# A change to a kernel

A Trainium2 kernel in raw Bass. Each change is traced through the code before it is run; then its result is given, and at the end why.

## The inputs

From the reference program:

~~~python
kernel_name = 'mk_adj_resnorm_d1_adj_r2_f45fdc'
_drawn_inputs = setup_inputs
def setup_inputs(seed: int=0):
    np.random.seed(seed)
    _w = jnp.asarray
    def _rec_inputs():
        import jax
        import jax.numpy as jnp
        _gk = jax.random.key(seed)
        x = -0.0002928 + 1 * jax.random.normal(jax.random.fold_in(_gk, 1), (16, 512, 256), jnp.float32)
        _w = (1.0 + jnp.arange(512, dtype=jnp.float32)) ** (-0.5)
        _w = _w / _w.mean()
        _pij = jnp.clip(0.015625 * _w[:, None] * _w[None, :], 0.0, 1.0)
        _a = jax.random.uniform(jax.random.fold_in(_gk, 2), (16, 512, 512)) < _pij
        adj = _a.astype(jnp.int32)
        return (x, adj)
    x, adj = _rec_inputs()
    def _L0_gnn_setup():
        import jax, jax.numpy as jnp
        import numpy as np
        L = 3
        D = 256
        B, N = (8, 512)
        EPS = 1e-05
        def layernorm(x, gamma, beta):
            mu = jnp.mean(x, axis=-1, keepdims=True)
            var = jnp.var(x, axis=-1, keepdims=True)
            return (x - mu) * jax.lax.rsqrt(var + EPS) * gamma + beta
        key = jax.random.key(seed)
        ks = jax.random.split(key, 12)
        s = 1.0 / np.sqrt(D)
        node_features = jax.random.normal(ks[0], (B, N, D), dtype=jnp.float32)
        adjacency_matrix = jax.random.randint(ks[1], (B, N, N), 0, 2, dtype=jnp.int32)
        return {'node_features': node_features, 'adjacency_matrix': adjacency_matrix, 'attn_w': jax.random.normal(ks[2], (L, 2 * D), dtype=jnp.float32) * (1.0 / np.sqrt(2 * D)), 'attn_b': jax.random.normal(ks[3], (L,), dtype=jnp.float32) * 0.01, 'W1': jax.random.normal(ks[4], (L, D, 4 * D), dtype=jnp.float32) * s, 'b1': jnp.zeros((L, 4 * D), dtype=jnp.float32), 'W2': jax.random.normal(ks[5], (L, 4 * D, D), dtype=jnp.float32) * (1.0 / np.sqrt(4 * D)), 'b2': jnp.zeros((L, D), dtype=jnp.float32), 'g1': jnp.ones((L, D), dtype=jnp.float32), 'beta1': jnp.zeros((L, D), dtype=jnp.float32), 'g2': jnp.ones((L, D), dtype=jnp.float32), 'beta2': jnp.zeros((L, D), dtype=jnp.float32)}
    _L0_gnn_all = _L0_gnn_setup()
    _L0_gnn_in = {k: v for k, v in _L0_gnn_all.items() if k in ('attn_w', 'attn_b', 'W1', 'b1', 'W2', 'b2', 'g1', 'beta1', 'g2', 'beta2')}
    del _L0_gnn_all
    return {'x': x, 'adj': adj, 'L0_gnn_attn_w': _L0_gnn_in['attn_w'], 'L0_gnn_attn_b': _L0_gnn_in['attn_b'], 'L0_gnn_W1': _L0_gnn_in['W1'], 'L0_gnn_b1': _L0_gnn_in['b1'], 'L0_gnn_W2': _L0_gnn_in['W2'], 'L0_gnn_b2': _L0_gnn_in['b2'], 'L0_gnn_g1': _L0_gnn_in['g1'], 'L0_gnn_beta1': _L0_gnn_in['beta1'], 'L0_gnn_g2': _L0_gnn_in['g2'], 'L0_gnn_beta2': _L0_gnn_in['beta2']}
def setup_inputs(seed=0):
    import zlib
    import numpy as np
    out = dict(_drawn_inputs(seed))
    spreads = {'L0_gnn_b1': (0.0, 0.1),
     'L0_gnn_b2': (0.0, 0.1),
     'L0_gnn_g1': (1.0, 0.2),
     'L0_gnn_beta1': (0.0, 0.1),
     'L0_gnn_g2': (1.0, 0.2),
     'L0_gnn_beta2': (0.0, 0.1)}
    factors = {'L0_gnn_attn_b': 64.0}
    for name, (base, spread) in spreads.items():
        noise = np.random.default_rng([zlib.crc32(name.encode()), seed]).standard_normal(out[name].shape)
        drawn = base * np.exp(spread * noise) if base else spread * noise
        out[name] = jnp.asarray(drawn.astype(out[name].dtype))
    for name, factor in factors.items():
        out[name] = (out[name] * factor).astype(out[name].dtype)
    return out
~~~

## The kernel

This version passes the check below.

~~~python
from contextlib import ExitStack
import concourse.bass as bass
from concourse import mybir
ALU = mybir.AluOpType
ACT = mybir.ActivationFunctionType
F32 = mybir.dt.float32
F32R = mybir.dt.float32r
BF16 = mybir.dt.bfloat16
I32 = mybir.dt.int32
P = 128
EPS = 1e-5
SLOPE = 0.2
BIG = 1e30
LOWEST = -3e38
UNIT = 16
F1_BANKS = 3
G_RING = 4
POOL_LO = (6, 7)
def steps(done, of):
    assert UNIT % of == 0
    return done * (UNIT // of)
class Unit:
    def __init__(self, layer, graph16, graphs):
        self.layer, self.graph16, self.graphs = layer, graph16, graphs
        self.at = graph16 + layer * graphs * UNIT
    def has_before(self, n=1):
        return not isinstance(self.at, int) or self.at >= n * UNIT
    def first_of_layer(self):
        return isinstance(self.graph16, int) and self.graph16 == 0
    def is_first(self):
        return isinstance(self.at, int) and self.at == 0
def gnn_program(nc, x, adj, attn_w, attn_b, w1, b1, w2, b2, g1, beta1, g2, beta2, out):
    B, N, D = x.shape
    L, _, F = w1.shape
    NT = N // P
    DT = D // P
    FT = F // P
    NP = NT // 2
    assert NT == 4 and 2 * D == 512 and N == 512 and UNIT % FT == 0
    x_mid = nc.dram_tensor("x_mid", [(L - 1) * B * P, NT * D], F32)
    x_rows = x.rearrange("b n d -> (b n) d")
    out_rows = out.rearrange("b n d -> (b n) d")
    adj_rows = adj.rearrange("b i j -> (b i) j")
    def node_rows(flat, first):
        return flat[bass.ds(first, N), :].rearrange("(t p) d -> p t d", p=P)
    with ExitStack() as ctx:
        def sb(name, shape, dt=F32):
            return ctx.enter_context(nc.sbuf_tensor(name, shape, dt))
        def psum(name):
            return ctx.enter_context(nc.psum_tensor(name, [P, 512], F32))
        def sem(name):
            return ctx.enter_context(nc.semaphore(name))
        ident = sb("ident", [P, P])
        eye_int = sb("eye_int", [P, P], I32)
        eps_t = sb("eps_t", [P, NT])
        neg_half = sb("neg_half", [P, NT])
        neg_one = sb("neg_one", [P, NT])
        attn_w_bc = sb("attn_w_bc", [P, L, 2, D])
        attn_b_bc = sb("attn_b_bc", [P, L])
        g1_bc = sb("g1_bc", [P, L, D])
        beta1_bc = sb("beta1_bc", [P, L, D])
        b2_bc = sb("b2_bc", [P, L, D])
        g2_bc = sb("g2_bc", [P, L, D])
        beta2_bc = sb("beta2_bc", [P, L, D])
        b1_col = sb("b1_col", [P, L, FT])
        w_stage = sb("w_stage", [P, DT * F])
        w1_hi = sb("w1_hi", [P, DT, F], F32R)
        w1_lo = sb("w1_lo", [P, DT, F], F32R)
        w2_hi = sb("w2_hi", [P, FT, D], F32R)
        w2_lo = sb("w2_lo", [P, FT, D], F32R)
        adj_t = sb("adj_t", [P, NT, N], I32)
        no_edge = sb("no_edge", [P, NT, N], BF16)
        x_t = sb("x_t", [P, NT, D])
        x_hi = sb("x_hi", [P, NT, D], F32R)
        x_lo = sb("x_lo", [P, NT, D], F32R)
        dot_junk = sb("dot_junk", [P, 4, D], BF16)
        s_i = sb("s_i", [P, NT])
        s_j = sb("s_j", [P, NT])
        row_max = sb("row_max", [P, NT])
        top = sb("top", [P, NT])
        top_leaky = sb("top_leaky", [P, NT])
        shift_pos = sb("shift_pos", [P, NT])
        shift_neg = sb("shift_neg", [P, NT])
        score = sb("score", [P, NT, N])
        prob = sb("prob", [P, NT, N])
        denom = sb("denom", [P, NT])
        x_res = sb("x_res", [P, NT, D])
        recip = sb("recip", [P, NT])
        pt_hi = sb("pt_hi", [P, NT, N], F32R)
        pt_lo = sb("pt_lo", [P, NT, N], F32R)
        y1 = sb("y1", [P, NT, D])
        stats1 = sb("stats1", [P, NT, 6])
        mv1 = sb("mv1", [P, NT, 2])
        var1 = sb("var1", [P, NT])
        rstd1 = sb("rstd1", [P, NT])
        h = sb("h", [P, NT, D])
        ht_hi = sb("ht_hi", [P, DT, N], F32R)
        ht_lo = sb("ht_lo", [P, DT, N], F32R)
        h_b2 = sb("h_b2", [P, NT, D])
        hid = sb("hid", [P, G_RING, N])
        hid_hi = sb("hid_hi", [P, FT, N], F32R)
        hid_lo = sb("hid_lo", [P, FT, N], F32R)
        y2 = sb("y2", [P, NT, D])
        stats2 = sb("stats2", [P, NT, 6])
        mv2 = sb("mv2", [P, NT, 2])
        var2 = sb("var2", [P, NT])
        rstd2 = sb("rstd2", [P, NT])
        mr2 = sb("mr2", [P, NT])
        nmr2 = sb("nmr2", [P, NT])
        x_new = sb("x_new", [P, NT, D])
        x_first = sb("x_first", [P, NT, D])
        stats3 = sb("stats3", [P, NT, 6])
        mv3 = sb("mv3", [P, NT, 2])
        var3 = sb("var3", [P, NT])
        rstd3 = sb("rstd3", [P, NT])
        mr3 = sb("mr3", [P, NT])
        nmr3 = sb("nmr3", [P, NT])
        ps_hid = [psum(f"ps_hid{i}") for i in range(F1_BANKS)]
        ps_turn = [psum(f"ps_turn{i}") for i in range(2)]
        ps_acc = [psum(f"ps_acc{i}") for i in range(NP)]
        ps_sj = psum("ps_sj")
        params_in = sem("params_in")
        consts_set = sem("consts_set")
        ident_set = sem("ident_set")
        w_in = sem("w_in")
        w_hi_set = sem("w_hi_set")
        w_lo_set = sem("w_lo_set")
        adj_in = sem("adj_in")
        x_in = sem("x_in")
        x_res_in = sem("x_res_in")
        x_first_in = sem("x_first_in")
        stored = sem("stored")
        diag_set = sem("diag_set")
        masked = sem("masked")
        dotted = sem("dotted")
        spread = sem("spread")
        scored = sem("scored")
        shifted = sem("shifted")
        exped = sem("exped")
        prob_set = sem("prob_set")
        x_hi_set = sem("x_hi_set")
        x_lo_set = sem("x_lo_set")
        turned = sem("turned")
        pt_hi_set = sem("pt_hi_set")
        pt_lo_set = sem("pt_lo_set")
        recip_set = sem("recip_set")
        agg_done = sem("agg_done")
        y1_set = sem("y1_set")
        moments1 = sem("moments1")
        rstd1_set = sem("rstd1_set")
        centered1 = sem("centered1")
        h_set = sem("h_set")
        h_turned = sem("h_turned")
        ht_hi_set = sem("ht_hi_set")
        ht_lo_set = sem("ht_lo_set")
        h_b2_set = sem("h_b2_set")
        hid_done = sem("hid_done")
        hid_set = sem("hid_set")
        hid_hi_set = sem("hid_hi_set")
        hid_lo_vec = sem("hid_lo_vec")
        hid_lo_pool = sem("hid_lo_pool")
        ff_done = sem("ff_done")
        y2_set = sem("y2_set")
        moments2 = sem("moments2")
        rstd2_set = sem("rstd2_set")
        normed2 = sem("normed2")
        scaled2 = sem("scaled2")
        x_new_set = sem("x_new_set")
        y3_set = sem("y3_set")
        moments3 = sem("moments3")
        rstd3_set = sem("rstd3_set")
        normed3 = sem("normed3")
        VEC_LO = [k for k in range(FT) if k not in POOL_LO]
        N_PARAMS = 8
        def last(u):
            return u.layer == L - 1
        def at_last(u):
            return u.graph16
        def slots(eng, slot):
            def unit(i):
                return Unit(i // B, i % B * UNIT, B) if 0 <= i < L * B else None
            def peeled(i):
                slot(unit(i - 1), unit(i), unit(i + 1), unit(i + 2))
            peeled(-2)
            peeled(-1)
            for layer in range(L):
                first = 2 if layer == 0 else 1
                for graph in range(first):
                    peeled(layer * B + graph)
                with eng.Fori(first, B - 2) as graph:
                    slot(*(Unit(layer, (graph + k) * UNIT, B) for k in (-1, 0, 1, 2)))
                peeled(layer * B + B - 2)
                peeled(layer * B + B - 1)
            peeled(L * B)
        block = ctx.enter_context(nc.Block())
        @block.sync
        def _(sp):
            def load_weights(n):
                if n:
                    sp.wait_ge(w_hi_set, n)
                    sp.wait_ge(w_lo_set, n)
                layer, second = divmod(n, 2)
                w, k = (w2, FT) if second else (w1, DT)
                sp.dma_start(w_stage[:, :].rearrange("p (k f) -> p k f", k=k),
                             w[layer].rearrange("(k p) f -> p k f", p=P)).then_inc(w_in, 16)
            def known(value):
                return value if isinstance(value, int) else sp.snap(sp.to_reg(value))
            def source_of_x(u):
                if u.layer == 0:
                    return node_rows(x_rows, known(u.graph16 * (N // UNIT))), None
                here = known(u.graph16 * (P // UNIT) + (u.layer - 1) * B * P)
                return x_mid[bass.ds(here, P), :], known(u.at + UNIT - B * UNIT)
            def load_x(tile, source, layer_before, signal):
                if layer_before is not None:
                    sp.wait_ge(stored, layer_before)
                    sp.dma_start(tile[:, :, :].rearrange("p t d -> p (t d)"), source).then_inc(signal, 16)
                else:
                    sp.dma_start(tile[:, :, :], source).then_inc(signal, 16)
            def load_prepare(u):
                source, layer_before = source_of_x(u)
                adj_source = node_rows(adj_rows, known(u.graph16 * (N // UNIT)))
                at = known(u.at)
                if u.has_before():
                    sp.wait_ge(masked, at)
                sp.dma_start(adj_t[:, :, :], adj_source).then_inc(adj_in, 16)
                if u.has_before():
                    sp.wait_ge(dotted, at)
                    sp.wait_ge(x_lo_set, at)
                load_x(x_t, source, layer_before, x_in)
            def load_residual(u):
                source, layer_before = source_of_x(u)
                at = known(u.at)
                if u.has_before():
                    sp.wait_ge(y1_set, at)
                load_x(x_res, source, layer_before, x_res_in)
            def load_first(u):
                source = node_rows(x_rows, known(u.graph16 * (N // UNIT)))
                at = known(at_last(u))
                if not u.first_of_layer():
                    sp.wait_ge(y3_set, at)
                sp.dma_start(x_first[:, :, :], source).then_inc(x_first_in, 16)
            def store(u):
                at = known(u.at)
                if last(u):
                    ready, full = normed3, known(at_last(u) + UNIT)
                    target = node_rows(out_rows, known(u.graph16 * (N // UNIT)))
                    tile = x_new[:, :, :]
                else:
                    ready, full = x_new_set, known(u.at + UNIT)
                    target = x_mid[bass.ds(known(u.graph16 * (P // UNIT) + u.layer * B * P), P), :]
                    tile = x_new[:, :, :].rearrange("p t d -> p (t d)")
                if u.has_before():
                    sp.wait_ge(stored, at)
                sp.wait_ge(ready, full)
                sp.dma_start(target, tile).then_inc(stored, 16)
            load_prepare(Unit(0, 0, B))
            sp.dma_start(attn_w_bc[:, :, :, :].rearrange("p l s d -> p (l s d)"),
                         attn_w.rearrange("l s -> (l s)").partition_broadcast(P)).then_inc(params_in, 16)
            sp.dma_start(attn_b_bc[:, :], attn_b.partition_broadcast(P)).then_inc(params_in, 16)
            load_weights(0)
            for tile, param in ((g1_bc, g1), (beta1_bc, beta1), (b2_bc, b2), (g2_bc, g2), (beta2_bc, beta2)):
                sp.dma_start(tile[:, :, :].rearrange("p l d -> p (l d)"),
                             param.rearrange("l d -> (l d)").partition_broadcast(P)).then_inc(params_in, 16)
            with nc.allow_non_contiguous_dma(reason="b1 by partition, once"):
                sp.dma_start(b1_col[:, :, :], b1.rearrange("l (k p) -> p l k", p=P)).then_inc(params_in, 16)
            def slot(prev, u, v, w):
                if w and not w.is_first():
                    load_prepare(w)
                if v and v.is_first():
                    load_weights(1)
                if v:
                    load_residual(v)
                if prev and last(prev):
                    load_first(prev)
                if prev:
                    store(prev)
                if u and u.first_of_layer() and u.layer > 0:
                    load_weights(2 * u.layer + 1)
                if u and u.first_of_layer() and u.layer + 1 < L:
                    load_weights(2 * u.layer + 2)
            slots(sp, slot)
            sp.wait_ge(stored, L * B * UNIT)
        @block.gpsimd
        def _(pool):
            tt = nc.gpsimd.tensor_tensor
            def weight_lo(n):
                hi, lo = (w2_hi, w2_lo) if n % 2 else (w1_hi, w1_lo)
                k = FT if n % 2 else DT
                pool.wait_ge(w_hi_set, n + 1)
                tt(lo[:, :, :], w_stage[:, :].rearrange("p (k f) -> p k f", k=k), hi[:, :, :],
                   ALU.subtract).then_inc(w_lo_set, 1)
            def self_loops(u):
                for t in range(NT):
                    if t == 0:
                        pool.wait_ge(adj_in, u.at + UNIT)
                    blk = adj_t[:, t, t * P:(t + 1) * P]
                    tt(blk, blk, eye_int[:, :], ALU.add).then_inc(diag_set, steps(1, NT))
            def split_x(u):
                pool.wait_ge(x_hi_set, u.at + UNIT)
                tt(x_lo[:, :, :], x_t[:, :, :], x_hi[:, :, :], ALU.subtract).then_inc(x_lo_set, UNIT)
            def rstd_of(u_at, pair, moments, mv, var, rstd, signal, of):
                s = slice(2 * pair, 2 * pair + 2)
                pool.wait_ge(moments, u_at + steps(4 * pair + 4, 8))
                tt(var[:, s], mv[:, s, 1], eps_t[:, s], ALU.add).then_inc(signal, steps(1, of))
                pool.wait_ge(signal, u_at + steps((pair * of) // 2 + 1, of))
                tt(rstd[:, s], var[:, s], neg_half[:, s], ALU.pow).then_inc(signal, steps(1, of))
            def offset_of(u_at, pair, mv, rstd, mr, nmr, signal):
                s = slice(2 * pair, 2 * pair + 2)
                pool.wait_ge(signal, u_at + steps(4 * pair + 2, 8))
                tt(mr[:, s], mv[:, s, 0], rstd[:, s], ALU.mult).then_inc(signal, steps(1, 8))
                pool.wait_ge(signal, u_at + steps(4 * pair + 3, 8))
                tt(nmr[:, s], mr[:, s], neg_one[:, s], ALU.mult).then_inc(signal, steps(1, 8))
            def add_b2(u):
                if u.has_before():
                    pool.wait_ge(y2_set, u.at)
                for t in range(NT):
                    pool.wait_ge(h_set, u.at + steps(t + 1, NT))
                    tt(h_b2[:, t, :], h[:, t, :], b2_bc[:, u.layer, :], ALU.add).then_inc(h_b2_set, steps(1, NT))
            def affine2(u):
                for t in range(NT):
                    pool.wait_ge(normed2, u.at + steps(t + 1, NT))
                    tt(x_new[:, t, :], x_new[:, t, :], g2_bc[:, u.layer, :], ALU.mult)\
                        .then_inc(scaled2, steps(1, NT))
                for t in range(NT):
                    pool.wait_ge(scaled2, u.at + steps(t + 1, NT))
                    tt(x_new[:, t, :], x_new[:, t, :], beta2_bc[:, u.layer, :], ALU.add)\
                        .then_inc(x_new_set, steps(1, NT))
            def hidden_lo(u, n):
                k = POOL_LO[n]
                if n == 0 and u.has_before():
                    pool.wait_ge(ff_done, u.at)
                pool.wait_ge(hid_hi_set, u.at + steps(k + 1, FT))
                tt(hid_lo[:, k, :], hid[:, k % G_RING, :], hid_hi[:, k, :], ALU.subtract)\
                    .then_inc(hid_lo_pool, steps(1, len(POOL_LO)))
            nc.gpsimd.memset(ident[:, :], 0.0).then_inc(ident_set, 1)
            nc.gpsimd.memset(eye_int[:, :], 0).then_inc(ident_set, 1)
            nc.gpsimd.memset(eps_t[:, :], EPS).then_inc(consts_set, 1)
            nc.gpsimd.memset(neg_half[:, :], -0.5).then_inc(consts_set, 1)
            nc.gpsimd.memset(neg_one[:, :], -1.0).then_inc(consts_set, 1)
            pool.wait_ge(ident_set, 2)
            nc.gpsimd.affine_select(out=ident[:, :], in_=ident[:, :], compare_op=ALU.not_equal, fill=1.0,
                                    base=0, pattern=[[-1, P]], channel_multiplier=1).then_inc(ident_set, 1)
            pool.wait_ge(ident_set, 3)
            nc.gpsimd.tensor_copy(eye_int[:, :], ident[:, :]).then_inc(ident_set, 1)
            pool.wait_ge(ident_set, 4)
            pool.wait_ge(consts_set, 3)
            pool.wait_ge(params_in, 16 * N_PARAMS)
            def slot(prev, u, v, w):
                if prev:
                    rstd_of(prev.at, 0, moments2, mv2, var2, rstd2, rstd2_set, 8)
                    offset_of(prev.at, 0, mv2, rstd2, mr2, nmr2, rstd2_set)
                if w:
                    self_loops(w)
                if prev:
                    rstd_of(prev.at, 1, moments2, mv2, var2, rstd2, rstd2_set, 8)
                    offset_of(prev.at, 1, mv2, rstd2, mr2, nmr2, rstd2_set)
                    affine2(prev)
                if u:
                    add_b2(u)
                if prev and last(prev):
                    for pair in range(NP):
                        rstd_of(at_last(prev), pair, moments3, mv3, var3, rstd3, rstd3_set, 8)
                        offset_of(at_last(prev), pair, mv3, rstd3, mr3, nmr3, rstd3_set)
                if v and v.is_first():
                    weight_lo(0)
                if v:
                    rstd_of(v.at, 0, moments1, mv1, var1, rstd1, rstd1_set, 4)
                if u and u.first_of_layer() and u.layer > 0:
                    weight_lo(2 * u.layer + 1)
                if u:
                    for n in range(len(POOL_LO)):
                        hidden_lo(u, n)
                if v:
                    rstd_of(v.at, 1, moments1, mv1, var1, rstd1, rstd1_set, 4)
                if v and v.is_first():
                    weight_lo(1)
                if w:
                    split_x(w)
                if v and v.first_of_layer() and v.layer > 0:
                    weight_lo(2 * v.layer)
            slots(pool, slot)
        @block.scalar
        def _(act):
            def weight_hi(n):
                hi, k = (w2_hi, FT) if n % 2 else (w1_hi, DT)
                act.wait_ge(w_in, 16 * (n + 1))
                if n > 1:
                    act.wait_ge(ff_done if n % 2 else hid_done, n // 2 * B * UNIT)
                nc.scalar.activation(hi[:, :, :], w_stage[:, :].rearrange("p (k f) -> p k f", k=k), ACT.Copy)\
                    .then_inc(w_hi_set, 1)
            def mask(u):
                act.wait_ge(diag_set, u.at + UNIT)
                if u.has_before():
                    act.wait_ge(scored, u.at)
                nc.scalar.activation(no_edge[:, :, :], adj_t[:, :, :], ACT.Relu, bias=BIG, scale=-BIG)\
                    .then_inc(masked, UNIT)
            def exps(u, pair):
                if pair == 0:
                    act.wait_ge(shifted, u.at + UNIT)
                    if u.has_before():
                        act.wait_ge(turned, u.at)
                for t in (2 * pair, 2 * pair + 1):
                    nc.scalar.activation(prob[:, t, :], score[:, t, :], ACT.Exp, bias=shift_pos[:, t:t + 1])\
                        .then_inc(exped, steps(1, 2 * NT))
                for t in (2 * pair, 2 * pair + 1):
                    act.wait_ge(exped, u.at + steps(2 * pair + t + 1, 2 * NT))
                    nc.scalar.activation(score[:, t, :], score[:, t, :], ACT.Exp, bias=shift_neg[:, t:t + 1],
                                         scale=SLOPE).then_inc(exped, steps(1, 2 * NT))
            def split_x(u):
                act.wait_ge(x_in, u.at + UNIT)
                if u.has_before():
                    act.wait_ge(agg_done, u.at)
                nc.scalar.activation(x_hi[:, :, :], x_t[:, :, :], ACT.Copy).then_inc(x_hi_set, UNIT)
            def prob_hi(u, jt):
                if jt == 0 and u.has_before():
                    act.wait_ge(agg_done, u.at)
                act.wait_ge(turned, u.at + steps(jt + 1, NT))
                nc.scalar.activation(pt_hi[:, jt, :], ps_turn[jt % 2][:, :], ACT.Copy)\
                    .then_inc(pt_hi_set, steps(1, NT))
            def h_hi(u, pair):
                if pair == 0 and u.has_before():
                    act.wait_ge(hid_done, u.at)
                act.wait_ge(h_turned, u.at + steps(pair + 1, NP))
                nc.scalar.activation(ht_hi[:, :, pair * 2 * P:(pair + 1) * 2 * P],
                                     ps_turn[pair][:, :].rearrange("p (k n) -> p k n", k=DT), ACT.Copy)\
                    .then_inc(ht_hi_set, steps(1, NP))
            def gelu(u, k):
                if k >= G_RING or u.has_before():
                    free = k - G_RING
                    back = u.at if free >= 0 else u.at - UNIT
                    free %= FT
                    if free in POOL_LO:
                        act.wait_ge(hid_lo_pool, back + steps(POOL_LO.index(free) + 1, len(POOL_LO)))
                    else:
                        act.wait_ge(hid_lo_vec, back + steps(free + 1, FT))
                act.wait_ge(hid_done, u.at + steps(k + 1, FT))
                nc.scalar.activation(hid[:, k % G_RING, :], ps_hid[k % F1_BANKS][:, :], ACT.Gelu,
                                     bias=b1_col[:, u.layer, k:k + 1]).then_inc(hid_set, steps(1, FT))
            def hidden_hi(u, k):
                if k == 0 and u.has_before():
                    act.wait_ge(ff_done, u.at)
                act.wait_ge(hid_set, u.at + steps(k + 1, FT))
                nc.scalar.activation(hid_hi[:, k, :], hid[:, k % G_RING, :], ACT.Copy)\
                    .then_inc(hid_hi_set, steps(1, FT))
            def normalize2(u, pair):
                act.wait_ge(rstd2_set, u.at + steps(4 * pair + 4, 8))
                if pair == 0 and u.has_before():
                    act.wait_ge(stored, u.at)
                for t in (2 * pair, 2 * pair + 1):
                    nc.scalar.activation(x_new[:, t, :], y2[:, t, :], ACT.Identity, bias=nmr2[:, t:t + 1],
                                         scale=rstd2[:, t:t + 1]).then_inc(normed2, steps(1, NT))
            def normalize3(u, pair):
                act.wait_ge(rstd3_set, at_last(u) + steps(4 * pair + 4, 8))
                for t in (2 * pair, 2 * pair + 1):
                    nc.scalar.activation(x_new[:, t, :], x_new[:, t, :], ACT.Identity, bias=nmr3[:, t:t + 1],
                                         scale=rstd3[:, t:t + 1]).then_inc(normed3, steps(1, NT))
            act.wait_ge(params_in, 16 * N_PARAMS)
            def slot(prev, u, v, w):
                if v:
                    prob_hi(v, 0)
                    prob_hi(v, 1)
                for k in range(FT):
                    if u:
                        gelu(u, k)
                    if v and k == 0:
                        prob_hi(v, 2)
                        prob_hi(v, 3)
                    if u and k > 0:
                        hidden_hi(u, k - 1)
                    if w and k == 1:
                        mask(w)
                    if prev and k in (2, 3):
                        normalize2(prev, k - 2)
                if u:
                    hidden_hi(u, FT - 1)
                if prev and last(prev):
                    for pair in range(NP):
                        normalize3(prev, pair)
                if u and u.first_of_layer() and u.layer > 0:
                    weight_hi(2 * u.layer + 1)
                if v and v.is_first():
                    weight_hi(0)
                if w:
                    split_x(w)
                    for pair in range(NP):
                        exps(w, pair)
                if v:
                    if v.is_first():
                        weight_hi(1)
                    h_hi(v, 0)
                    h_hi(v, 1)
                    if v.first_of_layer() and v.layer > 0:
                        weight_hi(2 * v.layer)
            slots(act, slot)
        @block.tensor
        def _(pe):
            def hidden(u, k):
                if k == 0:
                    pe.wait_ge(ht_lo_set, u.at + UNIT)
                    if u.first_of_layer():
                        pe.wait_ge(w_lo_set, 2 * u.layer + 1)
                if k >= F1_BANKS or u.has_before():
                    free = k - F1_BANKS
                    if free < 0:
                        free = max(j for j in range(FT) if j % F1_BANKS == k) - FT
                    pe.wait_ge(hid_set, u.at + steps(free + 1, FT))
                cols = slice(k * P, (k + 1) * P)
                terms = [(w, ht, d) for d in range(DT) for w, ht in ((w1_hi, ht_hi), (w1_hi, ht_lo), (w1_lo, ht_hi))]
                for n, (w, ht, d) in enumerate(terms):
                    mm = nc.tensor.matmul(ps_hid[k % F1_BANKS][:, :], w[:, d, cols], ht[:, d, :],
                                          start=(n == 0), stop=(n == len(terms) - 1))
                mm.then_inc(hid_done, steps(1, FT))
            def turn_prob(u, jt):
                if jt == 0:
                    pe.wait_ge(prob_set, u.at + UNIT)
                if jt >= 2:
                    pe.wait_ge(pt_lo_set, u.at + steps(jt - 1, NT))
                elif u.has_before():
                    pe.wait_ge(ht_lo_set, u.at - UNIT + steps(jt + 1, NP))
                for it in range(NT):
                    mm = nc.tensor.transpose(ps_turn[jt % 2][:, it * P:(it + 1) * P],
                                             prob[:, it, jt * P:(jt + 1) * P], ident[:, :])
                mm.then_inc(turned, steps(1, NT))
            def spread_sj(u):
                pe.wait_ge(dotted, u.at + UNIT)
                if u.has_before():
                    pe.wait_ge(scored, u.at)
                for t in range(NT):
                    mm = nc.tensor.matmul(ps_sj[:, t * P:(t + 1) * P], s_j[:, t:t + 1].to_broadcast([P, P]),
                                          ident[:, :], start=True, stop=True)
                mm.then_inc(spread, UNIT)
            def aggregate(u, t):
                pair, half = divmod(t, 2)
                if t == 0:
                    pe.wait_ge(pt_lo_set, u.at + UNIT)
                    pe.wait_ge(x_lo_set, u.at + UNIT)
                if half == 0 and u.has_before(2):
                    pe.wait_ge(y2_set, u.at - 2 * UNIT + steps(2 * pair + 2, NT))
                cols = slice(t * P, (t + 1) * P)
                terms = [(p, xs, jt) for jt in range(NT)
                         for p, xs in ((pt_hi, x_hi), (pt_hi, x_lo), (pt_lo, x_hi))]
                for n, (p, xs, jt) in enumerate(terms):
                    mm = nc.tensor.matmul(ps_acc[pair][:, half * D:(half + 1) * D], p[:, jt, cols],
                                          xs[:, jt, :], start=(n == 0), stop=(n == len(terms) - 1))
                if half:
                    mm.then_inc(agg_done, steps(1, NP))
            def feed(u, t, next_unit):
                pair, half = divmod(t, 2)
                if t == 0:
                    pe.wait_ge(hid_lo_vec, u.at + UNIT)
                    pe.wait_ge(hid_lo_pool, u.at + UNIT)
                    if u.first_of_layer():
                        pe.wait_ge(w_lo_set, 2 * u.layer + 2)
                if half == 0 and next_unit:
                    pe.wait_ge(y1_set, next_unit.at + steps(2 * pair + 2, NT))
                cols = slice(t * P, (t + 1) * P)
                terms = [(g, w, k) for k in range(FT) for g, w in ((hid_hi, w2_hi), (hid_hi, w2_lo), (hid_lo, w2_hi))]
                for n, (g, w, k) in enumerate(terms):
                    mm = nc.tensor.matmul(ps_acc[pair][:, half * D:(half + 1) * D], g[:, k, cols], w[:, k, :],
                                          start=(n == 0), stop=(n == len(terms) - 1))
                if half:
                    mm.then_inc(ff_done, steps(1, NP))
            def turn_h(u, pair):
                pe.wait_ge(h_set, u.at + steps(2 * pair + 2, NT))
                pe.wait_ge(pt_lo_set, u.at + steps(pair + 3, NT))
                for d in range(DT):
                    for half in range(2):
                        mm = nc.tensor.transpose(ps_turn[pair][:, (2 * d + half) * P:(2 * d + half + 1) * P],
                                                 h[:, 2 * pair + half, d * P:(d + 1) * P], ident[:, :])
                mm.then_inc(h_turned, steps(1, NP))
            pe.wait_ge(ident_set, 3)
            def slot(prev, u, v, w):
                if v:
                    turn_prob(v, 0)
                    turn_prob(v, 1)
                for k in range(FT):
                    if u:
                        hidden(u, k)
                    if v and k == 0:
                        turn_prob(v, 2)
                        turn_prob(v, 3)
                    if v and k in (2, 3, 5, 7):
                        aggregate(v, (2, 3, 5, 7).index(k))
                    if w and k == 4:
                        spread_sj(w)
                if u:
                    feed(u, 0, v)
                    feed(u, 1, v)
                if v:
                    turn_h(v, 0)
                if u:
                    feed(u, 2, v)
                if v:
                    turn_h(v, 1)
                if u:
                    feed(u, 3, v)
            slots(pe, slot)
        @block.vector
        def _(dve):
            v_ = nc.vector
            def dots(u, t):
                if t == 0:
                    dve.wait_ge(x_in, u.at + UNIT)
                    if u.has_before():
                        dve.wait_ge(spread, u.at)
                        dve.wait_ge(prob_set, u.at)
                elif t >= 2:
                    dve.wait_ge(dotted, u.at + steps(2 * t - 2, 2 * NT))
                v_.tensor_tensor_reduce(dot_junk[:, 2 * t % 4, :], x_t[:, t, :], attn_w_bc[:, u.layer, 0, :],
                                        1.0, attn_b_bc[:, u.layer:u.layer + 1], ALU.mult, ALU.add,
                                        s_i[:, t:t + 1]).then_inc(dotted, steps(1, 2 * NT))
                v_.tensor_tensor_reduce(dot_junk[:, (2 * t + 1) % 4, :], x_t[:, t, :], attn_w_bc[:, u.layer, 1, :],
                                        1.0, 0.0, ALU.mult, ALU.add,
                                        s_j[:, t:t + 1]).then_inc(dotted, steps(1, 2 * NT))
            def scores(u, t):
                if t == 0:
                    dve.wait_ge(spread, u.at + UNIT)
                    dve.wait_ge(masked, u.at + UNIT)
                v_.tensor_tensor_reduce(score[:, t, :], ps_sj[:, :], no_edge[:, t, :], 1.0, LOWEST,
                                        ALU.subtract, ALU.max, row_max[:, t:t + 1])\
                    .then_inc(scored, steps(1, NT))
            def shifts(u):
                dve.wait_ge(scored, u.at + UNIT)
                v_.tensor_tensor(top[:, :], row_max[:, :], s_i[:, :], ALU.add).then_inc(shifted, steps(1, 4))
                dve.wait_ge(shifted, u.at + steps(1, 4))
                v_.scalar_tensor_tensor(out=top_leaky[:, :], in0=top[:, :], scalar=SLOPE, in1=top[:, :],
                                        op0=ALU.mult, op1=ALU.max).then_inc(shifted, steps(1, 4))
                dve.wait_ge(shifted, u.at + steps(2, 4))
                v_.tensor_tensor(shift_pos[:, :], s_i[:, :], top_leaky[:, :], ALU.subtract)\
                    .then_inc(shifted, steps(1, 4))
                v_.scalar_tensor_tensor(out=shift_neg[:, :], in0=s_i[:, :], scalar=SLOPE, in1=top_leaky[:, :],
                                        op0=ALU.mult, op1=ALU.subtract).then_inc(shifted, steps(1, 4))
            def probs(u, t):
                dve.wait_ge(exped, u.at + steps(t + 3 + 2 * (t // 2), 2 * NT))
                v_.scalar_tensor_tensor(out=prob[:, t, :], in0=prob[:, t, :], scalar=1.0, in1=score[:, t, :],
                                        op0=ALU.mult, op1=ALU.max, accum_out=denom[:, t:t + 1])\
                    .then_inc(prob_set, steps(1, NT))
            def prob_lo(u, jt):
                if jt == 0 and u.has_before():
                    dve.wait_ge(agg_done, u.at)
                dve.wait_ge(pt_hi_set, u.at + steps(jt + 1, NT))
                v_.tensor_tensor(pt_lo[:, jt, :], ps_turn[jt % 2][:, :], pt_hi[:, jt, :], ALU.subtract)\
                    .then_inc(pt_lo_set, steps(1, NT))
            def reciprocals(u):
                dve.wait_ge(prob_set, u.at + UNIT)
                v_.reciprocal(recip[:, :], denom[:, :]).then_inc(recip_set, UNIT)
            def residual1(u, pair):
                dve.wait_ge(agg_done, u.at + steps(pair + 1, NP))
                if pair == 0:
                    dve.wait_ge(recip_set, u.at + UNIT)
                    dve.wait_ge(x_res_in, u.at + UNIT)
                for half in range(2):
                    t = 2 * pair + half
                    v_.scalar_tensor_tensor(out=y1[:, t, :], in0=ps_acc[pair][:, half * D:(half + 1) * D],
                                            scalar=recip[:, t:t + 1], in1=x_res[:, t, :],
                                            op0=ALU.mult, op1=ALU.add).then_inc(y1_set, steps(1, NT))
            def moments(at, pair, ready, y, stats, mv, signal):
                for half in range(2):
                    t = 2 * pair + half
                    dve.wait_ge(ready, at + steps(t + 1, NT))
                    v_.bn_stats(stats[:, t, :], y[:, t, :]).then_inc(signal, steps(1, 8))
                for half in range(2):
                    t = 2 * pair + half
                    dve.wait_ge(signal, at + steps(4 * pair + 1 + half, 8))
                    v_.bn_aggr(mv[:, t, :], stats[:, t, :]).then_inc(signal, steps(1, 8))
            def affine1(u, pair):
                dve.wait_ge(rstd1_set, u.at + steps(2 * pair + 2, 4))
                if pair == 0 and u.has_before():
                    dve.wait_ge(h_turned, u.at)
                    dve.wait_ge(h_b2_set, u.at)
                for t in (2 * pair, 2 * pair + 1):
                    v_.scalar_tensor_tensor(out=h[:, t, :], in0=y1[:, t, :], scalar=mv1[:, t, 0:1],
                                            in1=g1_bc[:, u.layer, :], op0=ALU.subtract, op1=ALU.mult)\
                        .then_inc(centered1, steps(1, NT))
                for t in (2 * pair, 2 * pair + 1):
                    dve.wait_ge(centered1, u.at + steps(t + 1, NT))
                    v_.scalar_tensor_tensor(out=h[:, t, :], in0=h[:, t, :], scalar=rstd1[:, t:t + 1],
                                            in1=beta1_bc[:, u.layer, :], op0=ALU.mult, op1=ALU.add)\
                        .then_inc(h_set, steps(1, NT))
            def h_lo(u, pair):
                dve.wait_ge(ht_hi_set, u.at + steps(pair + 1, NP))
                cols = slice(pair * 2 * P, (pair + 1) * 2 * P)
                v_.tensor_tensor(ht_lo[:, :, cols], ps_turn[pair][:, :].rearrange("p (k n) -> p k n", k=DT),
                                 ht_hi[:, :, cols], ALU.subtract).then_inc(ht_lo_set, steps(1, NP))
            def hidden_lo(u, k):
                if k == 0 and u.has_before():
                    dve.wait_ge(ff_done, u.at)
                dve.wait_ge(hid_hi_set, u.at + steps(k + 1, FT))
                count = steps(1 if k != VEC_LO[-1] else FT - VEC_LO[-1], FT)
                v_.tensor_tensor(hid_lo[:, k, :], hid[:, k % G_RING, :], hid_hi[:, k, :], ALU.subtract)\
                    .then_inc(hid_lo_vec, count)
            def residual2(u, pair):
                dve.wait_ge(ff_done, u.at + steps(pair + 1, NP))
                dve.wait_ge(h_b2_set, u.at + steps(2 * pair + 2, NT))
                if pair == 0 and u.has_before():
                    dve.wait_ge(normed2, u.at)
                for half in range(2):
                    t = 2 * pair + half
                    v_.tensor_tensor(y2[:, t, :], ps_acc[pair][:, half * D:(half + 1) * D], h_b2[:, t, :],
                                     ALU.add).then_inc(y2_set, steps(1, NT))
            def residual3(u):
                dve.wait_ge(x_first_in, at_last(u) + UNIT)
                for t in range(NT):
                    dve.wait_ge(x_new_set, u.at + steps(t + 1, NT))
                    v_.tensor_tensor(x_new[:, t, :], x_new[:, t, :], x_first[:, t, :], ALU.add)\
                        .then_inc(y3_set, steps(1, NT))
            dve.wait_ge(params_in, 16 * N_PARAMS)
            def slot(prev, u, v, w):
                if prev:
                    residual2(prev, 1)
                    moments(prev.at, 1, y2_set, y2, stats2, mv2, moments2)
                if v:
                    prob_lo(v, 0)
                    prob_lo(v, 1)
                for k in range(FT):
                    if u and k in VEC_LO:
                        hidden_lo(u, k)
                    if v and k == 0:
                        prob_lo(v, 2)
                        prob_lo(v, 3)
                    if w and k in (1, 2):
                        dots(w, 2 * k - 2)
                        dots(w, 2 * k - 1)
                    if w and k == 4:
                        for t in range(NT):
                            scores(w, t)
                        shifts(w)
                    if v and k == 5:
                        reciprocals(v)
                        residual1(v, 0)
                        moments(v.at, 0, y1_set, y1, stats1, mv1, moments1)
                if prev and last(prev):
                    residual3(prev)
                    for pair in range(NP):
                        moments(at_last(prev), pair, y3_set, x_new, stats3, mv3, moments3)
                if v:
                    residual1(v, 1)
                    moments(v.at, 1, y1_set, y1, stats1, mv1, moments1)
                    affine1(v, 0)
                    affine1(v, 1)
                if w:
                    probs(w, 0)
                    probs(w, 1)
                if v:
                    h_lo(v, 0)
                if w:
                    probs(w, 2)
                    probs(w, 3)
                if u:
                    residual2(u, 0)
                    moments(u.at, 0, y2_set, y2, stats2, mv2, moments2)
                if v:
                    h_lo(v, 1)
            slots(dve, slot)
_INS = ["x", "adj", "L0_gnn_attn_w", "L0_gnn_attn_b", "L0_gnn_W1", "L0_gnn_b1", "L0_gnn_W2", "L0_gnn_b2",
        "L0_gnn_g1", "L0_gnn_beta1", "L0_gnn_g2", "L0_gnn_beta2"]
def kernel(**inputs):
    import numpy as _np
    import concourse.bacc as _bacc
    from concourse import mybir as _mybir
    from concourse.bass_utils import run_bass_kernel_spmd as _run
    nc = _bacc.Bacc("TRN2", target_bir_lowering=False, num_devices=1)
    arrays, args = {}, []
    for name in _INS:
        a = _np.ascontiguousarray(inputs[name])
        arrays[f"in_{name}"] = a
        args.append(nc.dram_tensor(f"in_{name}", a.shape, _mybir.dt.from_np(a.dtype), kind="ExternalInput").ap())
    out = nc.dram_tensor("out", inputs["x"].shape, _mybir.dt.float32, kind="ExternalOutput").ap()
    gnn_program(nc, *args, out)
    r = _run(nc, [arrays], core_ids=[0])
    return r.results[0]["out"]
~~~

## The check

Each version is built for the chip and then run in the instruction-level simulator with its race detector on. The run must end, and the outputs must be finite and agree with the reference within bounds. A version can fail by a data race, a semaphore race, a deadlock, NaN or inf, wrong values, a read of memory that it has not written, or a refusal by the build. The simulator fills memory that was never written with NaN and refuses most reads of bytes that still belong to an earlier tile.

## Change 1, to the kernel above

~~~diff
--- before.py
+++ after.py
@@ -15,7 +15,8 @@
 UNIT = 16
 F1_BANKS = 3
 G_RING = 4
-POOL_LO = (6, 7)
+POOL_LO = (5,)
+AGG_AFTER = (2, 4, 7, 7)
 def steps(done, of):
     assert UNIT % of == 0
     return done * (UNIT // of)
@@ -55,6 +56,8 @@
         eps_t = sb("eps_t", [P, NT])
         neg_half = sb("neg_half", [P, NT])
         neg_one = sb("neg_one", [P, NT])
+        zero_col = sb("zero_col", [P, 1])
+        gelu_probe = sb("gelu_probe", [P, 1])
         attn_w_bc = sb("attn_w_bc", [P, L, 2, D])
         attn_b_bc = sb("attn_b_bc", [P, L])
         g1_bc = sb("g1_bc", [P, L, D])
@@ -154,6 +157,7 @@
         ht_hi_set = sem("ht_hi_set")
         ht_lo_set = sem("ht_lo_set")
         h_b2_set = sem("h_b2_set")
+        gelu_ready = sem("gelu_ready")
         hid_done = sem("hid_done")
         hid_set = sem("hid_set")
         hid_hi_set = sem("hid_hi_set")
@@ -337,13 +341,14 @@
             nc.gpsimd.memset(eps_t[:, :], EPS).then_inc(consts_set, 1)
             nc.gpsimd.memset(neg_half[:, :], -0.5).then_inc(consts_set, 1)
             nc.gpsimd.memset(neg_one[:, :], -1.0).then_inc(consts_set, 1)
+            nc.gpsimd.memset(zero_col[:, :], 0.0).then_inc(consts_set, 1)
             pool.wait_ge(ident_set, 2)
             nc.gpsimd.affine_select(out=ident[:, :], in_=ident[:, :], compare_op=ALU.not_equal, fill=1.0,
                                     base=0, pattern=[[-1, P]], channel_multiplier=1).then_inc(ident_set, 1)
             pool.wait_ge(ident_set, 3)
             nc.gpsimd.tensor_copy(eye_int[:, :], ident[:, :]).then_inc(ident_set, 1)
             pool.wait_ge(ident_set, 4)
-            pool.wait_ge(consts_set, 3)
+            pool.wait_ge(consts_set, 4)
             pool.wait_ge(params_in, 16 * N_PARAMS)
             def slot(prev, u, v, w):
                 if prev:
@@ -354,28 +359,29 @@
                 if prev:
                     rstd_of(prev.at, 1, moments2, mv2, var2, rstd2, rstd2_set, 8)
                     offset_of(prev.at, 1, mv2, rstd2, mr2, nmr2, rstd2_set)
-                    affine2(prev)
                 if u:
                     add_b2(u)
-                if prev and last(prev):
-                    for pair in range(NP):
-                        rstd_of(at_last(prev), pair, moments3, mv3, var3, rstd3, rstd3_set, 8)
-                        offset_of(at_last(prev), pair, mv3, rstd3, mr3, nmr3, rstd3_set)
+                if prev:
+                    affine2(prev)
                 if v and v.is_first():
                     weight_lo(0)
-                if v:
-                    rstd_of(v.at, 0, moments1, mv1, var1, rstd1, rstd1_set, 4)
-                if u and u.first_of_layer() and u.layer > 0:
-                    weight_lo(2 * u.layer + 1)
                 if u:
                     for n in range(len(POOL_LO)):
                         hidden_lo(u, n)
+                if u and u.first_of_layer() and u.layer > 0:
+                    weight_lo(2 * u.layer + 1)
+                if v:
+                    rstd_of(v.at, 0, moments1, mv1, var1, rstd1, rstd1_set, 4)
                 if v:
                     rstd_of(v.at, 1, moments1, mv1, var1, rstd1, rstd1_set, 4)
                 if v and v.is_first():
                     weight_lo(1)
                 if w:
                     split_x(w)
+                if prev and last(prev):
+                    for pair in range(NP):
+                        rstd_of(at_last(prev), pair, moments3, mv3, var3, rstd3, rstd3_set, 8)
+                        offset_of(at_last(prev), pair, mv3, rstd3, mr3, nmr3, rstd3_set)
                 if v and v.first_of_layer() and v.layer > 0:
                     weight_lo(2 * v.layer)
             slots(pool, slot)
@@ -454,7 +460,12 @@
                 for t in (2 * pair, 2 * pair + 1):
                     nc.scalar.activation(x_new[:, t, :], x_new[:, t, :], ACT.Identity, bias=nmr3[:, t:t + 1],
                                          scale=rstd3[:, t:t + 1]).then_inc(normed3, steps(1, NT))
+            def load_gelu_table(u):
+                if u.has_before():
+                    act.wait_ge(gelu_ready, u.at)
+                nc.scalar.activation(gelu_probe[:, :], zero_col[:, :], ACT.Gelu).then_inc(gelu_ready, UNIT)
             act.wait_ge(params_in, 16 * N_PARAMS)
+            act.wait_ge(consts_set, 4)
             def slot(prev, u, v, w):
                 if v:
                     prob_hi(v, 0)
@@ -467,15 +478,12 @@
                         prob_hi(v, 3)
                     if u and k > 0:
                         hidden_hi(u, k - 1)
-                    if w and k == 1:
+                    if w and k == 2:
                         mask(w)
-                    if prev and k in (2, 3):
-                        normalize2(prev, k - 2)
+                    if prev and k in (4, 5):
+                        normalize2(prev, k - 4)
                 if u:
                     hidden_hi(u, FT - 1)
-                if prev and last(prev):
-                    for pair in range(NP):
-                        normalize3(prev, pair)
                 if u and u.first_of_layer() and u.layer > 0:
                     weight_hi(2 * u.layer + 1)
                 if v and v.is_first():
@@ -489,8 +497,13 @@
                         weight_hi(1)
                     h_hi(v, 0)
                     h_hi(v, 1)
+                if prev and last(prev):
+                    for pair in range(NP):
+                        normalize3(prev, pair)
+                if v:
                     if v.first_of_layer() and v.layer > 0:
                         weight_hi(2 * v.layer)
+                    load_gelu_table(v)
             slots(act, slot)
         @block.tensor
         def _(pe):
@@ -579,9 +592,10 @@
                     if v and k == 0:
                         turn_prob(v, 2)
                         turn_prob(v, 3)
-                    if v and k in (2, 3, 5, 7):
-                        aggregate(v, (2, 3, 5, 7).index(k))
-                    if w and k == 4:
+                    for t in range(NT):
+                        if v and AGG_AFTER[t] == k:
+                            aggregate(v, t)
+                    if w and k == 5:
                         spread_sj(w)
                 if u:
                     feed(u, 0, v)
@@ -706,18 +720,18 @@
                         .then_inc(y3_set, steps(1, NT))
             dve.wait_ge(params_in, 16 * N_PARAMS)
             def slot(prev, u, v, w):
+                if v:
+                    prob_lo(v, 0)
+                    prob_lo(v, 1)
                 if prev:
                     residual2(prev, 1)
                     moments(prev.at, 1, y2_set, y2, stats2, mv2, moments2)
                 if v:
-                    prob_lo(v, 0)
-                    prob_lo(v, 1)
+                    prob_lo(v, 2)
+                    prob_lo(v, 3)
                 for k in range(FT):
                     if u and k in VEC_LO:
                         hidden_lo(u, k)
-                    if v and k == 0:
-                        prob_lo(v, 2)
-                        prob_lo(v, 3)
                     if w and k in (1, 2):
                         dots(w, 2 * k - 2)
                         dots(w, 2 * k - 1)
@@ -725,14 +739,10 @@
                         for t in range(NT):
                             scores(w, t)
                         shifts(w)
-                    if v and k == 5:
+                    if v and k == 6:
                         reciprocals(v)
                         residual1(v, 0)
                         moments(v.at, 0, y1_set, y1, stats1, mv1, moments1)
-                if prev and last(prev):
-                    residual3(prev)
-                    for pair in range(NP):
-                        moments(at_last(prev), pair, y3_set, x_new, stats3, mv3, moments3)
                 if v:
                     residual1(v, 1)
                     moments(v.at, 1, y1_set, y1, stats1, mv1, moments1)
@@ -749,6 +759,10 @@
                 if u:
                     residual2(u, 0)
                     moments(u.at, 0, y2_set, y2, stats2, mv2, moments2)
+                if prev and last(prev):
+                    residual3(prev)
+                    for pair in range(NP):
+                        moments(at_last(prev), pair, y3_set, x_new, stats3, mv3, moments3)
                 if v:
                     h_lo(v, 1)
             slots(dve, slot)
~~~

### Trace

1. Hunks in order.
- `POOL_LO` goes from (6, 7) to (5,), and `AGG_AFTER = (2, 4, 7, 7)` is new. These touch `VEC_LO`, `hid_lo_vec`, `hid_lo_pool` and the placement of aggregates on `ps_acc`.
- New buffers are `zero_col` and `gelu_probe`, both [P, 1]. The new semaphore is `gelu_ready`.
- Pool gets one more memset on `consts_set`, and its wait goes from 3 to 4.
- Pool's slot is reordered: `add_b2(u)` before `affine2(prev)`, `hidden_lo` before `rstd_of(v, 0)`, and the moments3 work after `split_x(w)`.
- Scalar gets `load_gelu_table` and `wait_ge(consts_set, 4)`. `mask` moves to k == 2, `normalize2` to k 4 and 5, and `normalize3` after `h_hi`.
- Tensor takes aggregates from `AGG_AFTER`, and `spread_sj` moves to k == 5.
- Vector moves all `prob_lo` before the k loop, `residual1(v, 0)` to k == 6, and `residual3` with its moments after `residual2(u, 0)`.

2. Constants for `POOL_LO`. W1 is (3, 256, 1024), so F = 1024 and FT = 8. Then `VEC_LO = [k for k in range(FT) if k not in POOL_LO]` is [0, 1, 2, 3, 4, 6, 7]. Before the change it was [0..5].
Pool side: `steps(1, len(POOL_LO))` = steps(1, 1) = 16 for k = 5, so `hid_lo_pool` rises 16 a unit. That agrees with `pe.wait_ge(hid_lo_pool, u.at + UNIT)`.

3. Vector side: does `hid_lo_vec` also rise by 16 a unit? The line is `count = steps(1 if k != VEC_LO[-1] else FT - VEC_LO[-1], FT)`.
Old: k = 0..4 give 2 each, making 10. k = 5 gives steps(3, 8) = 6, for a total of 16.
New: k = 0 gives 2, k = 1 gives 4, k = 2 gives 6, k = 3 gives 8, k = 4 gives 10. k = 6 gives 12. k = 7 is `VEC_LO[-1]`, and FT - 7 = 1, so it adds steps(1, 8) = 2, for a total of 14. The formula pays back only chunks after the last vector chunk. The hole at k = 5 is not paid.

4. Who needs 16? `feed(u, 0, v)` has `pe.wait_ge(hid_lo_vec, u.at + UNIT)`. For unit 0 this is 16, against 14 from unit 0. Could unit 1 supply the rest? `hidden_lo(u, 0)` on Vector for unit 1 begins with `dve.wait_ge(ff_done, u.at)`, that is ff_done >= 16. `ff_done` is incremented only in `feed`, by 8 after t = 1 and 8 after t = 3. Tensor is stopped at `feed(unit 0, 0)`, so `ff_done` stays 0. Vector cannot pass, and no other line increments `hid_lo_vec`. The cycle is closed.

5. Does some earlier wait in unit 0 stop first, or a wrong one pass early? Ring waits in `gelu`, unit 0: k = 4 has free = 0 and waits vec >= 2. k = 5, 6, 7 wait for 4, 6, 8. All are given by in-order chunks. In unit 1, k = 2 has free = -2 % 8 = 6 and waits back + 14 = 14. This is a larger value than the 12 published by chunk 6, reached by chunk 7. It is never reached wrongly early.

6. Slot -1 (v = unit 0, w = unit 1), to see whether the run gets as far as slot 0. Tensor: turns 0 and 1, turns 2 and 3 at k = 0, aggregate 0 at k = 2, aggregate 1 at k = 4, spread of unit 1 at k = 5, aggregates 2 and 3 at k = 7.
Vector: all four `prob_lo`, dots of unit 1, then scores at k = 4, which wait for spread >= 32. Tensor reaches that spread with only `prob_lo` and dots of unit 1 done, and both precede it on Vector. Then `residual1(v, 0)` waits for agg_done >= 8, which the aggregates give.
Scalar: mask of unit 1 waits for `diag_set` from Pool's `self_loops`, then `weight_hi(0)`, `split_x`, `exps`, `weight_hi(1)`, `h_hi`. Pool: `weight_lo(0)`, both `rstd_of`, `weight_lo(1)`. `rstd_of(v, 1)` needs Vector's `residual1(v, 1)`, which waits on none of `weight_lo(1)`. This slot closes.

7. Slot 0 (u = unit 0, v = 1, w = 2). Vector's `prob_lo(1, 2)` and `(1, 3)` now come before `hidden_lo(0, 0)`. They need `pt_hi_set` from `prob_hi(1, 2)`, which on Scalar follows only `gelu(0, 0)`. That one needs `hidden(0, 0)`, with no ring wait. `turn_prob(1, 2)` follows `hidden(0, 0)` and needs `pt_lo_set` from `prob_lo(1, 0)`. No cycle here.
Pool's `hidden_lo(0, 5)` comes after `add_b2(0)`, whose `h_set` was set in slot -1. `hidden(0, 7)` needs hid_set for k = 4, and `gelu(0, 7)` needs vec >= 8. Both are met. Tensor therefore reaches `feed(0, 0)`.

8. Races before that point. `gelu_probe` and `zero_col`: four memsets raise `consts_set` to 4, and Scalar waits for 4 before any probe. Each later probe waits for its predecessor through `act.wait_ge(gelu_ready, u.at)`. Vector's moved `prob_lo` keeps its `agg_done` and `pt_hi_set` waits. `residual1(v, 0)` reads `ps_acc[0]` after agg_done reports that pair, while Tensor writes `ps_acc[1]`, another bank. `spread_sj` keeps its `scored` wait, so `ps_sj` is not overwritten under the scores. `mask` and `split_x` keep theirs. Nothing turns up.

9. Operands: a Gelu ACTIVATE on a [P, 1] SBUF operand is an ordinary one, the memset is fp32 in SBUF, and the two new buffers hold 8 bytes a partition. The later moves (`normalize2`, `affine2`, `normalize3`, `residual3`) mostly act in slots with `prev`, from slot 1 on. Tensor never gets there.

10. Weighing: the one certain fault is the missing 2 counts on `hid_lo_vec`, met by unit 0's `feed` on every schedule. Tensor waits for 16 with 14 present, and Vector waits for `ff_done` from Tensor. Nothing found precedes it. The forecast is a hang.

Verdict before the run: it deadlocks (chance of passing: 2 in 100).

### Result

The version deadlocked.

~~~text
DeadlockException: Deadlock detected!
simulate(): machine quiescent with 5 timeline(s) still parked — deadlock:
  Core 0: PE waits for DVE, DVE waits for ACT, ACT waits for PE.
  The program has branches, so an instruction said to be still to come may never run.
  Core 0: PE is stuck at I-3054 (EventSemaphore, just before kernel.py:572): hid_lo_vec (Sem139) is 14 and must be >= 16. DVE I-6464 (TensorTensor, kernel.py:704) would add 2, but comes 39 instructions after I-6421, where DVE is stuck; 83 more instructions would add to it.
  Core 0: DVE is stuck at I-6421 (EventSemaphore, just before kernel.py:697): ht_hi_set (Sem132) is 16 and must be >= 24. ACT I-1617 (Activation, kernel.py:430) would add 8, but comes 1 instruction after I-1616, where ACT is stuck; 23 more instructions would add to it.
  Core 0: ACT is stuck at I-1616 (EventSemaphore, just before kernel.py:430): h_turned (Sem131) is 16 and must be >= 24. PE I-3109 (Matmult, kernel.py:581) would add 8, but comes 54 instructions after I-3054, where PE is stuck; 23 more instructions would add to it.
  Core 0: SP is stuck at I-90 (DMACopy, kernel.py:259): x_new_set (Sem147) is 0 and must be >= 16. PL I-556 (TensorTensor, kernel.py:330) would add 4, but comes 38 instructions after I-517, where PL is stuck; 51 more instructions would add to it.
  Core 0: PL is stuck at I-517 (EventSemaphore, just before kernel.py:308): moments2 (Sem143) is 0 and must be >= 8. DVE I-6432 (BNStats, kernel.py:675) would add 2, but comes 10 instructions after I-6421, where DVE is stuck; 103 more instructions would add to it.
~~~

## Trying a fix

Step 3 found this fault: PE holds at `hid_lo_vec` 14, needing 16. The hole at chunk 5 is unpaid; the other four parked engines follow. Each Vector chunk must raise the count to its next chunk's index, which also repairs the thresholds 14 and 16 in `gelu`.

~~~diff
--- before.py
+++ after.py
@@ -701,5 +701,5 @@
                     dve.wait_ge(ff_done, u.at)
                 dve.wait_ge(hid_hi_set, u.at + steps(k + 1, FT))
-                count = steps(1 if k != VEC_LO[-1] else FT - VEC_LO[-1], FT)
+                count = steps((VEC_LO + [FT])[VEC_LO.index(k) + 1] - k, FT)
                 v_.tensor_tensor(hid_lo[:, k, :], hid[:, k % G_RING, :], hid_hi[:, k, :], ALU.subtract)\
                     .then_inc(hid_lo_vec, count)
~~~

Chunk 4 now adds 4, so the count runs 2, 4, 6, 8, 12, 14, 16 and `feed` gets its 16. Reaching 12 at chunk 4 releases nothing early: the `gelu` wait for chunk 5 uses `hid_lo_pool`, and the wait for chunk 6 asks for 14. The risk is a second fault in slots with `prev`, which the hang hid; the moved normalize, affine and residual work showed no cycle or lost wait there. Chance of passing: 90 in 100.

The patched version passed the check.

The run confirms that the missing count was the only fault the check sees; the patched version was not run on a chip. The patch cures the fault and gives up no part of the change. "Each Vector chunk must raise the count to its next chunk's index" is too strong: chunk 4 could stay at 10, if chunk 6 then brought the count to 14 and chunk 7 to 16.

## Why change 1 failed

The rule comes from the code: a wait needs increments that do not sit behind it. `feed` takes a full unit's count, and every later increment of `hid_lo_vec` lies behind work that Tensor has still to issue.

In the first kernel `POOL_LO` was (6, 7). The Pool chunks came last, and the final increment, steps(3, 8) = 6, paid for them. A chip would hang too; the Trainium skill's page on debugging hangs lists unsatisfiable semaphore waits as a cause.

The trace in hindsight. The forecast of a hang was right, with the true cause. Step 3 decided it with its total, and step 4 set that against the wait in `feed`.

Step 10 is false in "Vector waits for `ff_done` from Tensor". Vector stops earlier, in slot 0, at `ht_hi_set`, behind Scalar's wait for `h_turned`. Step 4's `ff_done` wait of unit 1 is in the code but was never reached.

Step 7 is false in "follows only `gelu(0, 0)`": `prob_hi(1, 0)` and `prob_hi(1, 1)` precede `prob_hi(1, 2)` too.

The result confirms that slot -1 closes. The patched version keeps the same moves and passed, so the check finds no fault in the moves that steps 6 to 9 looked at.

To carry over. When the set of chunks shared between two engines changes, sum each engine's semaphore increments over one unit and compare the total with the consumer's wait, above all where a gap moves from the end to the middle.
